# Replace the hand-spread step order with a cost-model list scheduler, and make the expert sums a step of their own

A Trainium2 kernel in raw Bass, reviewed for correctness before it was run.

## The reference

~~~python
import numpy as np
import jax
import jax.numpy as jnp
def _softmax(x, axis=-1):
    return jax.nn.softmax(x, axis=axis)
def _gelu(x):
    return jax.nn.gelu(x, approximate=True)
def _silu(x):
    return jax.nn.silu(x)
def _sigmoid(x):
    return jax.nn.sigmoid(x)
def _layernorm(x, axis=-1, eps=1e-05):
    m = jnp.mean(x, axis=axis, keepdims=True)
    v = jnp.var(x, axis=axis, keepdims=True)
    return (x - m) / jnp.sqrt(v + eps)
def _scatter_add(tgt, idx, src, axis=0):
    return tgt.at[idx].add(src)
def _segment_sum(src, seg, n):
    return jax.ops.segment_sum(src, seg, n)
kernel_name = 'mk_decoder_preln_d1_seqx_r8_4b6805'
def setup_inputs(seed: int=0):
    np.random.seed(seed)
    _w = jnp.asarray
    def _rec_inputs():
        import jax
        import jax.numpy as jnp
        _rk = jax.random.key(seed)
        x = 7.22e-05 + 1 * jax.random.normal(jax.random.fold_in(_rk, 1), (4, 512, 128), jnp.float32)
        _lenS = 512 - jax.random.randint(jax.random.fold_in(_rk, 7), (4,), 0, max(1, 512 // 4) + 1, jnp.int32)
        _lenS2 = 77 - jax.random.randint(jax.random.fold_in(_rk, 8), (4,), 0, max(1, 77 // 4) + 1, jnp.int32)
        _ctx_1024P = jax.random.normal(jax.random.fold_in(_rk, 11), (4, 16, 128), jnp.float32)
        _ctx_1024c = jax.random.dirichlet(jax.random.fold_in(_rk, 511), 0.3 * jnp.ones((16,), jnp.float32), (4, 77))
        _ctx_1024t = jnp.einsum('bsk,bkd->bsd', _ctx_1024c, _ctx_1024P)
        _ctx_1024t = _ctx_1024t * jax.lax.rsqrt(jnp.mean(jnp.square(_ctx_1024t)) + 1e-12) * 0.953939
        ctx_1024 = 4.13588e-05 + 0.999923 * (_ctx_1024t + 0.3 * jax.random.normal(jax.random.fold_in(_rk, 611), (4, 77, 128), jnp.float32))
        _validS = jnp.arange(512)[None, :] < _lenS[:, None]
        _validS2 = jnp.arange(77)[None, :] < _lenS2[:, None]
        _causal = jnp.tril(jnp.ones((512, 512), dtype=bool))
        mask_Bx1x1xS2_bk0 = jnp.logical_not(jnp.broadcast_to(_validS2[:, None, None, :], (4, 1, 1, 77)))
        return (x, ctx_1024, mask_Bx1x1xS2_bk0)
    x, ctx_1024, mask_Bx1x1xS2_bk0 = _rec_inputs()
    def _L0_attn_setup():
        import jax, jax.numpy as jnp
        import numpy as np
        B, T, C = (2, 256, 128)
        N = 16
        D = C // N
        key = jax.random.key(seed)
        ks = jax.random.split(key, 5)
        s = 1.0 / np.sqrt(C)
        return {'x': jax.random.normal(ks[0], (B, T, C), dtype=jnp.float32), 'Wq': jax.random.normal(ks[1], (C, C), dtype=jnp.float32) * s, 'bq': jnp.zeros((C,), dtype=jnp.float32), 'Wk': jax.random.normal(ks[2], (C, C), dtype=jnp.float32) * s, 'bk': jnp.zeros((C,), dtype=jnp.float32), 'Wv': jax.random.normal(ks[3], (C, C), dtype=jnp.float32) * s, 'bv': jnp.zeros((C,), dtype=jnp.float32), 'Wp': jax.random.normal(ks[4], (C, C), dtype=jnp.float32) * s, 'bp': jnp.zeros((C,), dtype=jnp.float32)}
    _L0_attn_all = _L0_attn_setup()
    _L0_attn_in = {k: v for k, v in _L0_attn_all.items() if k in ('Wq', 'bq', 'Wk', 'bk', 'Wv', 'bv', 'Wp', 'bp')}
    del _L0_attn_all
    def _L0_xattn_setup():
        import jax, jax.numpy as jnp
        import numpy as np
        B, S, D, H = (4, 256, 128, 16)
        DH = D // H
        def _split_heads(x):
            b, s, _ = x.shape
            return x.reshape(b, s, H, DH).transpose(0, 2, 1, 3)
        key = jax.random.key(seed)
        ks = jax.random.split(key, 8)
        scale = 1.0 / np.sqrt(D)
        return {'query': jax.random.normal(ks[0], (B, S, D), jnp.float32), 'key': jax.random.normal(ks[1], (B, S, D), jnp.float32), 'value': jax.random.normal(ks[2], (B, S, D), jnp.float32), 'mask': jax.random.randint(ks[3], (B, 1, 1, S), 0, 2).astype(jnp.bool_), 'Wq': jax.random.normal(ks[4], (D, D), jnp.float32) * scale, 'Wk': jax.random.normal(ks[5], (D, D), jnp.float32) * scale, 'Wv': jax.random.normal(ks[6], (D, D), jnp.float32) * scale, 'Wo': jax.random.normal(ks[7], (D, D), jnp.float32) * scale}
    _L0_xattn_all = _L0_xattn_setup()
    _L0_xattn_in = {k: v for k, v in _L0_xattn_all.items() if k in ('Wq', 'Wk', 'Wv', 'Wo')}
    del _L0_xattn_all
    def _L0_ffn_setup():
        import jax, jax.numpy as jnp
        import numpy as np
        B, S, D, E, K = (4, 256, 128, 8, 2)
        EPS, W_THRES, TEMP = (0.0001, 0.1, 1.0)
        key = jax.random.key(seed)
        k1, k2, k3, k4, k5 = jax.random.split(key, 5)
        x = jax.random.normal(k1, (B, S, D), dtype=jnp.float32)
        gate_W = jax.random.normal(k2, (D, E), dtype=jnp.float32) * 0.02
        gate_b = jnp.zeros((E,), dtype=jnp.float32)
        expert_W = jax.random.normal(k3, (E, D, D), dtype=jnp.float32) * 0.02
        expert_b = jnp.zeros((E, D), dtype=jnp.float32)
        return {'x': x, 'gate_W': gate_W, 'gate_b': gate_b, 'expert_W': expert_W, 'expert_b': expert_b}
    _L0_ffn_all = _L0_ffn_setup()
    _L0_ffn_in = {k: v for k, v in _L0_ffn_all.items() if k in ('gate_W', 'gate_b', 'expert_W', 'expert_b')}
    del _L0_ffn_all
    return {'x': x, 'ctx_1024': ctx_1024, 'mask_Bx1x1xS2_bk0': mask_Bx1x1xS2_bk0, 'L0_attn_Wq': _L0_attn_in['Wq'], 'L0_attn_bq': _L0_attn_in['bq'], 'L0_attn_Wk': _L0_attn_in['Wk'], 'L0_attn_bk': _L0_attn_in['bk'], 'L0_attn_Wv': _L0_attn_in['Wv'], 'L0_attn_bv': _L0_attn_in['bv'], 'L0_attn_Wp': _L0_attn_in['Wp'], 'L0_attn_bp': _L0_attn_in['bp'], 'L0_xattn_Wq': _L0_xattn_in['Wq'], 'L0_xattn_Wk': _L0_xattn_in['Wk'], 'L0_xattn_Wv': _L0_xattn_in['Wv'], 'L0_xattn_Wo': _L0_xattn_in['Wo'], 'L0_ffn_gate_W': _L0_ffn_in['gate_W'], 'L0_ffn_gate_b': _L0_ffn_in['gate_b'], 'L0_ffn_expert_W': _L0_ffn_in['expert_W'], 'L0_ffn_expert_b': _L0_ffn_in['expert_b']}
def reference(x, ctx_1024, mask_Bx1x1xS2_bk0, L0_attn_Wq, L0_attn_bq, L0_attn_Wk, L0_attn_bk, L0_attn_Wv, L0_attn_bv, L0_attn_Wp, L0_attn_bp, L0_xattn_Wq, L0_xattn_Wk, L0_xattn_Wv, L0_xattn_Wo, L0_ffn_gate_W, L0_ffn_gate_b, L0_ffn_expert_W, L0_ffn_expert_b):
    import jax
    import jax.numpy as jnp
    def _L0_attn_ref(x, Wq, bq, Wk, bk, Wv, bv, Wp, bp):
        import jax, jax.numpy as jnp
        import numpy as np
        B, T, C = (2, 256, 128)
        N = 16
        D = C // N
        Bx, Tx, Cx = x.shape
        q = (x @ Wq + bq).reshape(Bx, Tx, N, D).transpose(0, 2, 1, 3)
        k = (x @ Wk + bk).reshape(Bx, Tx, N, D).transpose(0, 2, 1, 3)
        v = (x @ Wv + bv).reshape(Bx, Tx, N, D).transpose(0, 2, 1, 3)
        scores = jnp.einsum('bntd,bnsd->bnts', q, k) / jnp.sqrt(jnp.float32(D))
        causal = jnp.tril(jnp.ones((Tx, Tx), dtype=bool))
        scores = jnp.where(causal[None, None], scores, -jnp.inf)
        attn = jax.nn.softmax(scores, axis=-1)
        out = jnp.einsum('bnts,bnsd->bntd', attn, v)
        out = out.transpose(0, 2, 1, 3).reshape(Bx, Tx, Cx)
        return out @ Wp + bp
    def _L0_xattn_ref(query, key, value, mask, Wq, Wk, Wv, Wo):
        import jax, jax.numpy as jnp
        import numpy as np
        B, S, D, H = (4, 256, 128, 16)
        DH = D // H
        def _split_heads(x):
            b, s, _ = x.shape
            return x.reshape(b, s, H, DH).transpose(0, 2, 1, 3)
        q = _split_heads(query @ Wq.T)
        k = _split_heads(key @ Wk.T)
        v = _split_heads(value @ Wv.T)
        scores = jnp.einsum('bhqd,bhkd->bhqk', q, k) / np.sqrt(DH).astype(np.float32)
        scores = jnp.where(mask, jnp.float32(-1000000000.0), scores)
        attn = jax.nn.softmax(scores, axis=-1)
        ctx = jnp.einsum('bhqk,bhkd->bhqd', attn, v)
        ctx = ctx.transpose(0, 2, 1, 3).reshape(query.shape[0], -1, H * DH)
        return ctx @ Wo.T
    def _L0_ffn_ref(x, gate_W, gate_b, expert_W, expert_b):
        import jax, jax.numpy as jnp
        import numpy as np
        B, S, D, E, K = (4, 256, 128, 8, 2)
        EPS, W_THRES, TEMP = (0.0001, 0.1, 1.0)
        scores = jnp.maximum((x @ gate_W + gate_b) / TEMP, EPS)
        p = jax.nn.softmax(scores, axis=-1)
        _, topk_idx = jax.lax.top_k(p, K)
        topk_mask = jax.nn.one_hot(topk_idx, E, dtype=p.dtype).sum(-2) > 0
        w = jnp.maximum(p, W_THRES)
        w_gather = jnp.take_along_axis(w, topk_idx, axis=-1)
        total = jax.lax.stop_gradient(w_gather.sum(-1, keepdims=True))
        w = w / total
        comb = jnp.where(topk_mask, w, jnp.zeros_like(w))
        y = jnp.einsum('bsd,edf->bsef', x, expert_W) + expert_b
        out = jnp.einsum('bsef,bse->bsf', y, comb) / K
        return out
    x = x + _L0_attn_ref(_layernorm(x, axis=-1), L0_attn_Wq, L0_attn_bq, L0_attn_Wk, L0_attn_bk, L0_attn_Wv, L0_attn_bv, L0_attn_Wp, L0_attn_bp)
    x = x + _L0_xattn_ref(_layernorm(x, axis=-1), ctx_1024, ctx_1024, mask_Bx1x1xS2_bk0, L0_xattn_Wq, L0_xattn_Wk, L0_xattn_Wv, L0_xattn_Wo)
    x = x + _L0_ffn_ref(_layernorm(x, axis=-1), L0_ffn_gate_W, L0_ffn_gate_b, L0_ffn_expert_W, L0_ffn_expert_b)
    return x
_drawn_inputs = setup_inputs
def setup_inputs(seed=0):
    import zlib
    import numpy as np
    out = dict(_drawn_inputs(seed))
    spreads = {'L0_attn_bq': (0.0, 0.519),
     'L0_attn_bk': (0.0, 0.8),
     'L0_attn_bv': (0.0, 0.1),
     'L0_attn_bp': (0.0, 0.1),
     'L0_ffn_gate_b': (0.0, 0.1),
     'L0_ffn_expert_b': (0.0, 0.27)}
    factors = {}
    for name, (base, spread) in spreads.items():
        noise = np.random.default_rng([zlib.crc32(name.encode()), seed]).standard_normal(out[name].shape)
        drawn = base * np.exp(spread * noise) if base else spread * noise
        out[name] = jnp.asarray(drawn.astype(out[name].dtype))
    for name, factor in factors.items():
        out[name] = (out[name] * factor).astype(out[name].dtype)
    return out
~~~

## The kernel before

This version passed the check below.

Parts that the change does not touch are left out, as marked.

~~~python
from contextlib import ExitStack
import numpy as np
import concourse.bass as bass
from concourse import mybir
F32 = mybir.dt.float32
BF16 = mybir.dt.bfloat16
U8 = mybir.dt.uint8
ALU = mybir.AluOpType
ACT = mybir.ActivationFunctionType
X_AXIS = mybir.AxisListType.X
B, S, D, H, E = 4, 512, 128, 16, 8
DH = D // H
S2 = 77
T = S // 128
PAIRS = H // 2
SCALE = float(1.0 / np.sqrt(np.float32(DH)))
MASKED = -1.0e9
FUTURE = -3.0e38
FLOOR, LEAST_WEIGHT, TOP_K = 1e-4, 0.1, 2
LN_EPS = 1e-5
VW = DH + 1
SLOT_ROWS = 6 * DH
MAX_ROW, ROWS = 96, 102
MASK_ROW, XMAX_ROW, XROWS = 96, 99, 105
Q_PARTS = (0, 0, 0, 1, 1, 2)
K_PARTS = (0, 1, 2, 0, 1, 0)
STACK_DMAS = 2 * len(Q_PARTS)
PEAKS = ([(0, [(p, None) for p in (2 * i, 2 * i + 1)]) for i in range(2)]
         + [(1, [(p, None)]) for p in range(4)]
         + [(t, [(p, s)]) for t in (2, 3) for p in range(4) for s in range(2)])
XPEAKS = [(t, h, n) for t in range(T) for h, n in ((0, 6), (6, 5), (11, 5))]
SCORES = ([[(0, j, 0)] for j in range(4)]
          + [[(0, j, 3), (128, j, 1)] for j in range(4)]
          + [[(0, j, 2), (256, j + 1, 2)] for j in (0, 2)])
PLACE = {(kt, j): (u, col) for u, unit in enumerate(SCORES) for col, j, kt in unit}
VALUES = [((0,), 1), ((1, 3), 3), ((2,), 4)]
XPROBS = 6
UNITS = 3
SUMMED_BY_DVE = ((B - 1, 1), (B - 1, 3))
TAKES = {"turn_x": 1.2, "ln_stats": 2.5, "ln_norm": 1.2, "project_q": 2, "project_k": 2, "split_q": 2,
         "project_v": 1, "split_k": 8, "turn_mix": 1.2, "add_attention": 1.8, "project_xq": 2.2, "split_xq": 11,
         "split_xpeaks": 1, "turn_xpeaks": 5, "xvalues": 1.2, "xmix": 1.2, "gate": 1, "choose": 4.5,
         "turn_gate": 1, "expert_bias": 1, "split_peaks": 1, "context_keys": 3, "split_context": 3}
def spread(items, lo, hi):
    takes = [TAKES.get(kind, 0.6) for kind, _, _ in items]
    return [(lo + (hi - lo) * (sum(takes[:i]) + 0.3) / sum(takes), x) for i, x in enumerate(items)]
def middle(items):
    takes = [TAKES.get(kind, 0.6) for kind, _, _ in items]
    return next(i for i in range(len(items)) if 2 * sum(takes[:i]) >= sum(takes))
def plan():
    def norm(b, n):
        return [("ln_stats", b, n)] * (b == 0 or n > 0) + [("ln_norm", b, n), ("turn_x", b, n)]
    def prepare(b):
        return norm(b, 0) + [("project_q", b, 0), ("project_k", b, 0), ("split_q", b, 0), ("project_v", b, 0),
                             ("split_k", b, 0)]
    def peaks(b, f):
        return [("peak", b, (f, u)) for u in range(len(PEAKS))] + [("split_peaks", b, f), ("turn_peaks", b, f)]
    def attend(b, f):
        out, late = [], []
        for g in (2 * f, 2 * f + 1):
            s = [("scores", b, (g, u)) for u in range(len(SCORES))]
            v = [("values", b, (g, v)) for v in range(3)]
            out += s[0:3] + late + s[3:6] + [v[0]] + s[6:] + [v[1]]
            late = [v[2], ("take_mix", b, g), ("mix", b, g)]
        out += late
        return out
    def cross(b):
        out = [("turn_mix", b, 0), ("add_attention", b, 0)] + norm(b, 1) + [("project_xq", b, 0), ("split_xq", b, 0)]
        out += [("xpeak", b, u) for u in range(len(XPEAKS))] + [("split_xpeaks", b, 0), ("turn_xpeaks", b, 0)]
        for g in range(4):
            out += [("xscores", b, h) for h in range(4 * g + 2 * (g > 0), min(4 * g + 6, H))]
            out += [("xvalues", b, g), ("xmix", b, g)]
        return out + [("turn_mix", b, 1), ("add_attention", b, 1)]
    def experts(b):
        out = norm(b, 2) + [("gate", b, 0), ("choose", b, 0)] + [("expert", b, u) for u in range(UNITS)]
        out += [("turn_gate", b, 0), ("expert_bias", b, 0)]
        return out + [("expert", b, u) for u in range(UNITS, 2 * T)] + [("store", b, 0)]
    context = [("context_keys", 0, 0), ("split_context", 0, 0)] + [("context_values", b, 0) for b in range(B)]
    steps = prepare(0) + [("ln_stats", b, 0) for b in range(1, B)] + context + peaks(0, 0)
    for b in range(B):
        tail = cross(b - 1) if b else []
        if 0 < b < B - 1:
            tail += experts(b - 1)
        half = middle(tail) if tail else 0
        first = spread(attend(b, 0), 0, 1) + spread(peaks(b, 1), 0, 0.8)
        second = spread(attend(b, 1), 0, 1)
        if b + 1 < B:
            first += spread(prepare(b + 1), 0, 0.8)
            second += spread(peaks(b + 1, 0), 0, 0.8)
        if tail:
            first += spread(tail[:half], 0, 1)
            second += spread(tail[half:], 0, 1)
        for part in (first, second):
            steps += [x for _, x in sorted(part, key=lambda y: y[0])]
    last = cross(B - 1)
    gap = last.index(("split_xq", B - 1, 0)) + 1
    return steps + last[:gap] + experts(B - 2) + last[gap:] + experts(B - 1)
SCHEDULE = plan()
def uses(*kinds):
    return {x: n + 1 for n, x in enumerate(x for x in SCHEDULE if x[0] in kinds)}
MISC = uses("context_keys", "context_values", "turn_x", "project_q", "project_k", "project_v", "turn_peaks", "mix", "turn_mix",
            "add_attention", "project_xq", "turn_xpeaks", "xvalues", "xmix", "gate", "turn_gate", "expert_bias")
UNIT = uses("scores", "xscores", "expert")
PEAK = uses("peak", "xpeak")
MIX = uses("take_mix")
STATS = uses("ln_stats")
NORM = uses("ln_norm")
NORMS = list(NORM)
MISC_OF_ACT = ("turn_x", "project_q", "project_k", "project_xq", "turn_peaks", "turn_xpeaks", "turn_mix",
               "turn_gate", "xvalues", "context_values")
MISC_OF_DVE = ("context_keys", "project_v", "mix", "xmix", "add_attention", "gate", "expert_bias")
def decoder_layer(nc, x, ctx_t, mask, wq, bq, wk, bk, wv, bv, wp, bp, xwq, xwk, xwv, xwo,
                  gate_w, gate_b, expert_w, expert_b, out):
    with ExitStack() as stack:
        def sb(name, shape, dt=F32):
            return stack.enter_context(nc.sbuf_tensor(name, shape, dt))
        def psum(name, shape):
            return stack.enter_context(nc.psum_tensor(name, shape, F32))
        def sem(name):
            return stack.enter_context(nc.semaphore(name))
        peak_ps = psum("peak_ps", [128, 2, 512])
        unit_ps = psum("unit_ps", [128, UNITS, 512])
        mix_ps = psum("mix_ps", [128, 512])
        misc_banks = psum("misc_banks", [128, 2, 512])
        wq_s, wk_s, wv_s, wp_s, xwq_s, xwk_s, xwv_s, xwo_s = (
            sb(n, [D, D]) for n in ("wq_s", "wk_s", "wv_s", "wp_s", "xwq_s", "xwk_s", "xwv_s", "xwo_s"))
        bq_s, bk_s = sb("bq_s", [D, 1]), sb("bk_s", [D, 1])
        bv_s, bp_s = sb("bv_s", [128, D]), sb("bp_s", [128, D])
        gate_w_s, gate_b_s = sb("gate_w_s", [D, E]), sb("gate_b_s", [128, E])
        expert_w_s = sb("expert_w_s", [D, E, D])
        expert_b_s = sb("expert_b_s", [T * E, T, D])
        ctx_s = sb("ctx_s", [D, B * S2])
        mask_s = sb("mask_s", [128, B * S2], U8)
        ident = sb("ident", [128, 128])
        ident_b = sb("ident_b", [128, 128], BF16)
        causal = sb("causal", [128, 4, 128], BF16)
        ones_b = sb("ones_b", [128, 512], BF16)
# ... lines 138 to 211 left out
        FIRST = [(wq_s[:], wq), (bq_s[:], bq), (wk_s[:], wk), (bk_s[:], bk), (wv_s[:], wv),
                 (bv_s[:], bv.partition_broadcast(128))]
        REST = [(xwk_s[:], xwk), (ctx_s[:], ctx_t), (mask_s[:], mask.partition_broadcast(128)), (xwv_s[:], xwv),
# ... lines 215 to 217 left out
        N_REST = len(REST)
        CLEARED = ["minus_half", "ident", "k_stack", "causal", "v_s", "xk_stack", "xv_s", "expert_b_s",
                   "rank"]
        N_XK = STACK_DMAS + 3 + 6
        def wait_cleared(eng, name):
            eng.wait_ge(cleared, CLEARED.index(name) + 1)
        PROJECTED = {"project_q": "q", "project_k": "k", "project_xq": "x"}
        SPLIT = {"split_q": "q", "split_k": "k", "split_xq": "x"}
# ... lines 226 to 229 left out
        def wait_unit_taken(eng, step):
            eng.wait_ge(unit_taken[UNIT[step] % UNITS], (UNIT[step] + UNITS - 1) // UNITS)
        def summed_by_pool(n):
            return sum(divmod(m, T) not in SUMMED_BY_DVE for m in range(n))
# ... lines 234 to 238 left out
        def _(sp):
            for b in range(B):
                sp.dma_start(state[:, b], x[b].rearrange("(t p) d -> p t d", p=128)).then_inc(x_loaded[b], 16)
                if b == 0:
                    for dst, src in FIRST:
# ... lines 244 to 247 left out
            def stack_free(b):
                if b >= 2:
                    sp.wait_ge(values_done, 12 * (b - 1))
            def copy_parts(n, nth, order, rows, cols, done):
                for part, ready in enumerate((high_ready[n], middle_ready[n], low_ready[n])):
                    sp.wait_ge(ready, nth)
                    for i in range(len(order)):
                        if order[i] == part:
                            for s in range(2):
                                sp.dma_start(rows(SLOT_ROWS * s + DH * i, s),
                                             parts[n][64 * s:64 * s + 64, part, 0:cols]).then_inc(done, 16)
            for step in SCHEDULE:
                kind, b, k = step
# ... lines 261 to 294 left out
                elif kind == "split_xq":
                    if b >= 1:
                        sp.wait_ge(misc_full, MISC[("xvalues", b - 1, 3)])
                    copy_parts("x", b + 2, Q_PARTS, lambda r, s: xq_stack[r:r + DH], S, stacked["x"][b % 2])
                elif kind == "turn_peaks":
                    wait_misc_taken(sp, MISC[step])
                    for s in range(2):
                        r = MAX_ROW + 3 * s
                        sp.dma_start(q_stack[r:r + 3, b % 2, 4 * k:4 * k + 4],
                                     peaks_t[12 * s:12 * s + 12, k]).then_inc(max_stacked[k], 16)
                elif kind == "turn_xpeaks":
                    wait_misc_taken(sp, MISC[step])
                    for s in range(2):
                        r = XMAX_ROW + 3 * s
                        sp.dma_start(xq_stack[r:r + 3], xpeaks_t[24 * s:24 * s + 24, :]).then_inc(xmax_stacked, 16)
                elif kind == "store":
                    sp.wait_ge(y_summed, summed_by_pool(T * (b + 1)))
                    if b == B - 1:
                        sp.wait_ge(y_summed_by_dve, len(SUMMED_BY_DVE))
                    sp.dma_start(out[b].rearrange("(t p) d -> p t d", p=128), state[:, b]).then_inc(stored, 16)
            sp.wait_ge(stored, 16 * B)
        @block.gpsimd
        def _(pool):
            gp = nc.gpsimd
            chain = [0]
            def link(ins):
                chain[0] += 1
                ins.then_inc(pool_chain, 1)
                pool.wait_ge(pool_chain, chain[0])
            def clear(buffer):
                v = buffer[:] if buffer.dtype == F32 else buffer[:].bitcast(F32)
# ... lines 326 to 331 left out
            def leave_rest(n, use, cols):
                wait_misc_taken(pool, use)
                gp.tensor_tensor(full[n][:, 0:cols], full[n][:, 0:cols], parts[n][:, 0, 0:cols],
                                 ALU.subtract).then_inc(rest_ready[n], 1)
            def low_part(n, cols, nth):
                pool.wait_ge(middle_ready[n], nth)
                gp.tensor_tensor(parts[n][:, 2, 0:cols], full[n][:, 0:cols], parts[n][:, 1, 0:cols],
                                 ALU.subtract).then_inc(low_ready[n], 1)
            for step in SCHEDULE:
                kind, b, k = step
                if kind == "ln_stats":
                    n = 3 * b + k
                    pool.wait_ge(var_ready, STATS[step])
                    if n == 0:
                        wait_cleared(pool, "minus_half")
                    gp.tensor_tensor(rstd[:, n], var[:, n], minus_half[:], ALU.pow).then_inc(rstd_ready, 1)
                    if n == 0:
# ... lines 349 to 353 left out
                        link(clear(v_s))
                        gp.memset(v_s[:, :, :, :, DH:DH + 1], 1.0).then_inc(cleared, 1)
                elif kind in PROJECTED:
                    leave_rest(PROJECTED[kind], MISC[step], S)
                elif kind in SPLIT:
                    low_part(SPLIT[kind], S, b + (2 if kind == "split_xq" else 1))
                    if kind == "split_k" and b == 0:
                        clear(xk_stack).then_inc(cleared, 1)
                        gp.memset(xv_s[:, :, :, DH:DH + 1], 1.0).then_inc(cleared, 1)
                        clear(expert_b_s).then_inc(cleared, 1)
                        for e in range(E):
                            last = gp.memset(rank[:, :, e:e + 1], float(E - e))
                        last.then_inc(cleared, 1)
                elif kind == "context_keys":
                    pool.wait_ge(high_ready["x"], 1)
                    gp.tensor_tensor(full["x"][:, 0:B * S2], full["x"][:, 0:B * S2], parts["x"][:, 0, 0:B * S2],
                                     ALU.subtract).then_inc(rest_ready["x"], 1)
                elif kind == "split_context":
                    low_part("x", B * S2, 1)
                elif kind == "scores":
                    grp, u = k
                    if u % 2 == 0:
                        continue
                    wait_unit_taken(pool, step)
                    p = probs[:, grp % 2, u - 1:u + 1, :]
                    if u < 4:
                        v, pattern = p[:, :, 0:128], [[0, 2], [1, 128]]
                    elif u < 8:
                        v, pattern = p[:, :, 0:256], [[0, 2], [0, 2], [1, 128]]
                    else:
                        v, pattern = p.rearrange("p b (c q) -> p (b c) q", q=256)[:, :, 0:128], [[0, 4], [1, 128]]
                    gp.affine_select(out=v, in_=v, compare_op=ALU.is_ge, fill=0.0, base=0, pattern=pattern,
                                     channel_multiplier=-1).then_inc(causal_done, 1)
                elif kind == "expert" and k % 2 and (b, k // 2) not in SUMMED_BY_DVE:
                    wait_unit_taken(pool, step)
                    t = k // 2
                    if T * b + t:
                        pool.wait_ge(y_summed, summed_by_pool(T * b + t))
                    y = yw[:, t % 2]
                    for n in (4, 2, 1):
                        link(gp.tensor_tensor(y[:, 0:n], y[:, 0:n], y[:, n:2 * n], ALU.add))
                    if t == 0:
                        wait_misc_taken(pool, MISC[("expert_bias", b, 0)])
                    gp.tensor_tensor(state[:, b, t], y[:, 0], state[:, b, t], ALU.add).then_inc(y_summed, 1)
        @block.scalar
        def _(act):
            ac = nc.scalar
            for step in SCHEDULE:
                kind, b, k = step
                if kind in MISC_OF_ACT:
                    act.wait_ge(misc_full, MISC[step])
                    misc, taken = misc_banks[:, MISC[step] % 2], misc_taken[MISC[step] % 2]
                if kind == "context_keys":
                    wait_misc_taken(act, MISC[step])
                    ac.copy(parts["x"][:, 0, 0:B * S2], full["x"][:, 0:B * S2]).then_inc(high_ready["x"], 1)
                elif kind == "split_context":
                    act.wait_ge(rest_ready["x"], 1)
                    ac.copy(parts["x"][:, 1, 0:B * S2], full["x"][:, 0:B * S2]).then_inc(middle_ready["x"], 1)
                elif kind == "context_values":
                    if b == 0:
                        wait_cleared(act, "xv_s")
                    ac.copy(xv_s[0:S2, b, :, 0:DH], misc[0:S2, 0:D].rearrange("p (h d) -> p h d", h=H)
                            ).then_inc(taken, 1)
                elif kind == "turn_x":
                    ac.copy(normed_t[k][:], misc).then_inc(taken, 1)
                elif kind in PROJECTED:
                    n = PROJECTED[kind]
                    if n == "x":
                        if b == 0:
                            act.wait_ge(xk_stacked, 16 * N_XK)
                        else:
                            act.wait_ge(stacked["x"][(b - 1) % 2], 16 * STACK_DMAS * ((b + 1) // 2))
                    else:
                        if b == 0:
                            act.wait_ge(first_loaded, 16 * len(FIRST))
                    if n != "x" and b:
                        act.wait_ge(stacked[n][(b - 1) % 2], 16 * STACK_DMAS * ((b + 1) // 2))
                    if n == "x":
                        ac.copy(parts[n][:, 0], misc).then_inc(high_ready[n], 1)
# ... lines 433 to 437 left out
                elif kind in SPLIT:
                    n = SPLIT[kind]
                    act.wait_ge(rest_ready[n], b + (2 if n == "x" else 1))
                    ac.copy(parts[n][:, 1], full[n][:]).then_inc(middle_ready[n], 1)
                elif kind == "turn_peaks":
                    if b:
                        act.wait_ge(max_stacked[k], 32 * b)
                    ac.copy(peaks_t[:, k], misc[0:24, 0:256].bitcast(BF16)).then_inc(taken, 1)
                elif kind == "turn_xpeaks":
                    if b:
                        act.wait_ge(xmax_stacked, 32 * b)
                    ac.copy(xpeaks_t[:], misc[0:48, 0:256].bitcast(BF16)).then_inc(taken, 1)
                elif kind == "scores":
                    grp, u = k
                    act.wait_ge(unit_full, UNIT[step])
                    n = 4 * b + grp
                    if n >= 2:
                        act.wait_ge(values_done, 3 * (n - 1))
                        act.wait_ge(causal_done, 5 * (n - 1))
                    ac.activation(probs[:, grp % 2, u, :], unit_bank(step), ACT.Exp,
                                  scale=SCALE).then_inc(unit_taken[UNIT[step] % UNITS], 1)
                elif kind == "xscores":
                    act.wait_ge(unit_full, UNIT[step])
                    n = H * b + k
                    if n >= XPROBS:
                        act.wait_ge(misc_full, MISC[("xvalues", *divmod((n - XPROBS) // 4, 4))])
                    ac.activation(xprobs[0:S2, n % XPROBS, :], unit_bank(step)[0:S2], ACT.Exp, scale=SCALE
                                  ).then_inc(unit_taken[UNIT[step] % UNITS], 1)
                elif kind == "take_mix":
                    act.wait_ge(values_done, 3 * (4 * b + k + 1))
                    if k or b:
                        act.wait_ge(misc_full, MISC[("mix", b, k - 1) if k else ("mix", b - 1, 3)])
                    ac.copy(mix_t[:, 0], mix_ps[:]).then_inc(mix_taken, 1)
                elif kind == "xvalues":
# ... lines 472 to 474 left out
                elif kind == "choose":
                    act.wait_ge(shifted_ready, b + 1)
                    ac.activation(g["exp"][:], g["shifted"][:], ACT.Exp).then_inc(exp_ready, 1)
                elif kind == "turn_gate":
                    ac.copy(comb_t[:], misc[0:T * E, 0:128]).then_inc(taken, 1)
        @block.vector
        def _(dve):
            ve = nc.vector
            chain = [0]
            def link(ins):
                chain[0] += 1
                ins.then_inc(dve_chain, 1)
                dve.wait_ge(dve_chain, chain[0])
            for step in SCHEDULE:
                kind, b, k = step
                if kind in MISC_OF_DVE:
                    dve.wait_ge(misc_full, MISC[step])
                    misc, taken = misc_banks[:, MISC[step] % 2], misc_taken[MISC[step] % 2]
                if kind == "context_keys":
                    dve.wait_ge(rest_loaded, 16 * N_REST)
                    wait_cleared(dve, "rank")
                    ve.tensor_scalar(keep[:], mask_s[:], -1.0, 1.0, ALU.mult, ALU.add)
                    link(ve.tensor_scalar(neg[:], mask_s[:], MASKED, None, ALU.mult))
# ... lines 498 to 502 left out
                elif kind == "ln_stats":
                    n = 3 * b + k
                    if k == 0:
                        dve.wait_ge(x_loaded[b], 16)
                    for t in range(T):
                        last = ve.bn_stats(stats[:, n, t], state[:, b, t])
# ... lines 509 to 511 left out
                    link(last)
                    ve.tensor_scalar(var[:, n], moments[:, n, :, 1], LN_EPS, None, ALU.add).then_inc(var_ready, 1)
                elif kind == "ln_norm":
                    n = 3 * b + k
                    i = NORM[step]
                    dve.wait_ge(rstd_ready, STATS[("ln_stats", b, k)])
                    if i > 2:
                        dve.wait_ge(misc_full, MISC[("turn_x", *NORMS[i - 3][1:])])
                    for t in range(T):
                        last = ve.tensor_scalar(normed[:, i % 2, t], state[:, b, t], moments[:, n, t, 0:1],
# ... lines 522 to 527 left out
                elif kind == "project_v":
                    if b == 0:
                        dve.wait_ge(first_loaded, 16 * len(FIRST))
                        wait_cleared(dve, "v_s")
                    if b >= 2:
                        dve.wait_ge(values_done, 12 * (b - 1))
                    ve.tensor_tensor(v_s[:, b % 2, :, :, 0:DH], misc.rearrange("p (t h d) -> p t h d", t=T, h=H),
                                     bv_s[:].rearrange("p (h d) -> p h d", h=H).unsqueeze(1).broadcast_to([128, T, H, DH]),
                                     ALU.add).then_inc(taken, 1)
                elif kind == "peak":
                    f, u = k
# ... lines 539 to 542 left out
                    dst = peaks[:, f, t].rearrange("p a s -> p (a s)")[:, 2 * p0 + (s0 or 0):2 * p0 + (s0 or 0) + n]
                    dve.wait_ge(peak_full, PEAK[step])
                    ve.tensor_reduce(dst, peak_bank(step)[:, 0:n * width].rearrange("p (h k) -> p h k", h=n),
                                     X_AXIS, ALU.max, negate=True).then_inc(peak_taken, 1)
                elif kind == "xpeak":
                    t, h, n = XPEAKS[k]
                    dve.wait_ge(peak_full, PEAK[step])
                    ve.tensor_reduce(xpeaks[:, t].rearrange("p a s -> p (a s)")[:, h:h + n],
                                     peak_bank(step)[:, 0:n * S2].rearrange("p (h k) -> p h k", h=n),
                                     X_AXIS, ALU.max, negate=True).then_inc(peak_taken, 1)
                elif kind in ("split_peaks", "split_xpeaks"):
                    if kind == "split_peaks":
# ... lines 555 to 561 left out
                    part = [dst[:, :, :, i, :].rearrange("p t s a -> p t a s") for i in range(3)]
                    dve.wait_ge(peak_taken, PEAK[last_peak])
                    if b:
                        dve.wait_ge(misc_full, MISC[prior])
                    link(ve.tensor_copy(part[0], src))
                    link(ve.tensor_tensor(left, src, part[0], ALU.subtract))
                    link(ve.tensor_copy(part[1], left))
                    ve.tensor_tensor(part[2], left, part[1], ALU.subtract).then_inc(done, 1)
                elif kind in ("mix", "xmix"):
                    i = int(kind == "xmix")
                    ps = misc.rearrange("p (t j c) -> p t j c", t=T, j=4)
                    if k == 0 and b:
                        dve.wait_ge(misc_full, MISC[("turn_mix", b - 1, i)])
                    link(ve.reciprocal(share[:, i], ps[:, :, :, DH]))
                    ve.tensor_tensor(mixed[:, i, :, 32 * k:32 * k + 32].rearrange("p t (j d) -> p t j d", j=4),
                                     ps[:, :, :, 0:DH], share[:, i].unsqueeze(3).broadcast_to([128, T, 4, DH]),
                                     ALU.mult).then_inc(taken, 1)
                elif kind == "add_attention":
                    st = state[:, b].rearrange("p t d -> p (t d)")
                    if k == 0:
                        link(ve.tensor_tensor(state[:, b], state[:, b], bp_s[:].unsqueeze(1).broadcast_to([128, T, D]),
                                              ALU.add))
                    ve.tensor_tensor(st, misc, st, ALU.add).then_inc(taken, 1)
                    wait_misc_taken(dve, MISC[step])
                elif kind == "expert_bias":
                    st = state[:, b].rearrange("p t d -> p (t d)")
                    ve.tensor_tensor(st, misc, st, ALU.add).then_inc(taken, 1)
                elif kind == "gate":
                    link(ve.tensor_tensor(g["scores"][:], misc[:, 0:T * E].rearrange("p (t e) -> p t e", t=T),
                                          gate_b_s[:].unsqueeze(1).broadcast_to([128, T, E]), ALU.add))
                    ve.tensor_scalar(g["scores"][:], g["scores"][:], FLOOR, None, ALU.max).then_inc(taken, 1)
                    wait_misc_taken(dve, MISC[step])
                    link(ve.tensor_reduce(g1["max"][:], g["scores"][:], X_AXIS, ALU.max))
                    ve.tensor_tensor(g["shifted"][:], g["scores"][:], wide(g1["max"]), ALU.subtract
                                     ).then_inc(shifted_ready, 1)
                elif kind == "choose":
                    dve.wait_ge(exp_ready, b + 1)
                    if b:
                        dve.wait_ge(misc_full, MISC[("turn_gate", b - 1, 0)])
                    link(ve.tensor_reduce(g1["sum"][:], g["exp"][:], X_AXIS, ALU.add))
                    link(ve.reciprocal(g1["inv"][:], g1["sum"][:]))
                    link(ve.tensor_tensor(g["p"][:], g["exp"][:], wide(g1["inv"]), ALU.mult))
                    for p, top, tied, ranked, best, one in (
                            ("p", "top", "tied", "ranked", "best", "first"),
                            ("left", "top2", "tied2", "ranked2", "best2", "second")):
                        link(ve.tensor_reduce(g1[top][:], g[p][:], X_AXIS, ALU.max))
                        link(ve.tensor_tensor(g[tied][:], g[p][:], wide(g1[top]), ALU.is_ge))
                        link(ve.tensor_tensor(g[ranked][:], g[tied][:], rank[:], ALU.mult))
                        link(ve.tensor_reduce(g1[best][:], g[ranked][:], X_AXIS, ALU.max))
                        link(ve.tensor_tensor(g[one][:], g[ranked][:], wide(g1[best]), ALU.is_ge))
                        if p == "p":
                            link(ve.scalar_tensor_tensor(out=g["left"][:], in0=g["first"][:], scalar=-4.0,
                                                         in1=g["p"][:], op0=ALU.mult, op1=ALU.add))
                    link(ve.tensor_tensor(g["chosen"][:], g["first"][:], g["second"][:], ALU.add))
                    link(ve.tensor_scalar(g["floored"][:], g["p"][:], LEAST_WEIGHT, None, ALU.max))
                    link(ve.tensor_tensor(g["kept"][:], g["floored"][:], g["chosen"][:], ALU.mult))
                    link(ve.tensor_reduce(g1["total"][:], g["kept"][:], X_AXIS, ALU.add))
                    link(ve.reciprocal(g1["inv_total"][:], g1["total"][:]))
                    ve.scalar_tensor_tensor(out=g["comb"][:], in0=g["kept"][:], scalar=1.0 / TOP_K,
                                            in1=wide(g1["inv_total"]), op0=ALU.mult, op1=ALU.mult
                                            ).then_inc(comb_ready, 1)
                    dve.wait_ge(comb_ready, b + 1)
                elif kind == "expert":
                    dve.wait_ge(unit_full, UNIT[step])
                    t, half = divmod(k, 2)
                    n = T * b + t
                    if n >= 2:
                        dve.wait_ge(y_summed, summed_by_pool(n - 1))
                    ve.tensor_tensor(yw[:, t % 2, 4 * half:4 * half + 4], unit_bank(step).rearrange("p (e d) -> p e d", d=D),
                                     g["comb"][:, t, 4 * half:4 * half + 4].unsqueeze(2).broadcast_to([128, E // 2, D]),
                                     ALU.mult).then_inc(unit_taken[UNIT[step] % UNITS], 1)
                    if half and (b, t) in SUMMED_BY_DVE:
                        wait_unit_taken(dve, step)
                        link(ve.tensor_reduce(y_total[:], yw[:, t % 2].rearrange("p e d -> p d e"), X_AXIS, ALU.add))
                        ve.tensor_tensor(state[:, b, t], y_total[:], state[:, b, t], ALU.add
                                         ).then_inc(y_summed_by_dve, 1)
        @block.tensor
        def _(pe):
            te = nc.tensor
            def misc_bank(use):
                return misc_banks[:, use % 2]
            def misc_free(use):
                if use > 2:
                    wait_misc_taken(pe, use - 2)
            def unit_free(step):
                n = UNIT[step]
                if n > UNITS:
                    pe.wait_ge(unit_taken[n % UNITS], (n - 1) // UNITS)
            def peak_free(step):
                if PEAK[step] > 2:
                    pe.wait_ge(peak_taken, PEAK[step] - 2)
            def product(weight, moving, use, tiles=False):
                misc_free(use)
                misc = misc_bank(use)
                if not tiles:
                    last = te.matmul(misc, weight[:], moving, start=True, stop=True)
                else:
                    cols = weight.shape[-1]
                    for t in range(T):
                        last = te.matmul(misc[:, cols * t:cols * t + cols], moving[:, 128 * t:128 * t + 128],
                                         weight[:], start=True, stop=True)
                last.then_inc(misc_full, 1)
            for step in SCHEDULE:
                kind, b, k = step
                use = MISC.get(step, 0)
                misc = misc_bank(use)
                if kind == "context_keys":
                    pe.wait_ge(rest_loaded, 16 * N_REST)
                    misc_free(use)
# ... lines 671 to 684 left out
                elif kind == "project_q":
                    wait_misc_taken(pe, MISC[("turn_x", b, 0)])
                    if b == 0:
                        pe.wait_ge(first_loaded, 16 * len(FIRST))
                    product(wq_s, normed_t[0][:], use)
                elif kind == "project_k":
# ... lines 691 to 693 left out
                elif kind == "project_xq":
                    wait_misc_taken(pe, MISC[("turn_x", b, 1)])
                    product(xwq_s, normed_t[1][:], use)
                elif kind == "gate":
                    wait_misc_taken(pe, MISC[("turn_x", b, 2)])
                    product(gate_w_s, normed_t[2], use, tiles=True)
                elif kind == "peak":
# ... lines 701 to 735 left out
                elif kind in ("turn_peaks", "turn_xpeaks"):
                    self_attention = kind == "turn_peaks"
                    src = peak_parts[:, k] if self_attention else xpeak_parts[:]
                    rows = 24 if self_attention else 48
                    pe.wait_ge(peaks_split if self_attention else xpeaks_split, 2 * b + k + 1 if self_attention else b + 1)
                    misc_free(use)
                    for t in range(T):
# ... lines 743 to 760 left out
                elif kind == "values":
# ... lines 762 to 764 left out
                    if v == 0:
                        if MIX[("take_mix", b, grp)] > 1:
                            pe.wait_ge(mix_taken, MIX[("take_mix", b, grp)] - 1)
                        wait_misc_taken(pe, MISC[("project_v", b, 0)])
                    for kt in tiles:
                        for j in range(4):
# ... lines 771 to 781 left out
                elif kind == "xvalues":
                    for h in range(4 * k, 4 * k + 4):
                        wait_unit_taken(pe, ("xscores", b, h))
                    misc_free(use)
                    for j in range(4):
# ... lines 787 to 789 left out
                elif kind in ("mix", "xmix"):
                    i = int(kind == "xmix")
                    if i:
                        wait_misc_taken(pe, MISC[("xvalues", b, k)])
                    else:
                        pe.wait_ge(mix_taken, MIX[("take_mix", b, k)])
# ... lines 796 to 828 left out
def kernel(**inputs):
# ... lines 830 to 849 left out
    args = [nc.dram_tensor(f"in_{k}", v.shape, mybir.dt.from_np(v.dtype), kind="ExternalInput").ap()
            for k, v in arrays.items()]
    out = nc.dram_tensor("out", (B, S, D), F32, kind="ExternalOutput").ap()
# ... lines 853 to 857 left out
~~~

## The change

All five engines walk one shared list, `SCHEDULE`. The change builds that list by simulating five ordered chains (cross, prepare, peaks, attend, experts) against estimated engine times, delays and PSUM-ring availability, always issuing the step that can start earliest. `needs` states the dependencies between chains. The sum over experts becomes its own step, `sum_experts`, so that it can be placed independently of the expert products.

~~~diff
--- before.py
+++ after.py
@@ -36,73 +36,150 @@
 VALUES = [((0,), 1), ((1, 3), 3), ((2,), 4)]
 XPROBS = 6
 UNITS = 3
 SUMMED_BY_DVE = ((B - 1, 1), (B - 1, 3))
-TAKES = {"turn_x": 1.2, "ln_stats": 2.5, "ln_norm": 1.2, "project_q": 2, "project_k": 2, "split_q": 2,
-         "project_v": 1, "split_k": 8, "turn_mix": 1.2, "add_attention": 1.8, "project_xq": 2.2, "split_xq": 11,
-         "split_xpeaks": 1, "turn_xpeaks": 5, "xvalues": 1.2, "xmix": 1.2, "gate": 1, "choose": 4.5,
-         "turn_gate": 1, "expert_bias": 1, "split_peaks": 1, "context_keys": 3, "split_context": 3}
-def spread(items, lo, hi):
-    takes = [TAKES.get(kind, 0.6) for kind, _, _ in items]
-    return [(lo + (hi - lo) * (sum(takes[:i]) + 0.3) / sum(takes), x) for i, x in enumerate(items)]
-def middle(items):
-    takes = [TAKES.get(kind, 0.6) for kind, _, _ in items]
-    return next(i for i in range(len(items)) if 2 * sum(takes[:i]) >= sum(takes))
-def plan():
+COSTS = {
+    "ln_stats": (0, "dve", 1.5, 1.6), "ln_norm": (0, "dve", 1.1, 0.1), "turn_x": (0.45, "act", 0.5, 0.1),
+    "project_q": (0.9, "act", 1.0, None), "project_k": (0.9, "act", 1.0, None), "project_v": (0.9, "dve", 0.6, None),
+    "project_xq": (0.9, "act", 1.0, 1.2), "split_q": (0, "act", 0.5, None), "split_k": (0, "act", 0.5, None),
+    "split_xq": (0, "act", 0.5, 0),
+    "peak": (0.3, "dve", 0.63, None), "split_peaks": (0, "dve", 0.7, 0.1), "turn_peaks": (0.25, "act", 0.3, 0),
+    "xpeak": (0.25, "dve", 0.6, None), "split_xpeaks": (0, "dve", 0.7, 0.1), "turn_xpeaks": (0.25, "act", 0.3, 0),
+    "scores": (0.27, "act", 0.5, None), "values": (0.9, None, 0, None), "take_mix": (0, "act", 0.5, 0.1),
+    "mix": (0.45, "dve", 0.6, None), "turn_mix": (0.45, "act", 0.5, 0.1), "add_attention": (0.9, "dve", 0.9, 0.1),
+    "xscores": (0.22, "act", 0.5, None), "xvalues": (0.95, "act", 0.5, None), "xmix": (0.45, "dve", 0.6, None),
+    "gate": (0.1, "dve", 0.8, 0.2), "choose": (0, "dve", 3.5, None), "turn_gate": (0.1, "act", 0.3, 0.1),
+    "expert_bias": (0.9, "dve", 0.6, None), "expert": (0.9, "dve", 0.6, None), "sum_experts": (0, "pool", 2.6, None),
+    "context_keys": (0.5, "dve", 2.5, 1.5), "split_context": (0, "act", 0.5, None),
+    "context_values": (0.3, "act", 0.3, None), "store": (0, None, 0, None)}
+REST_DELAY, K_DELAY, XQ_DELAY, MAX_DELAY, XMAX_DELAY, CAUSAL_DELAY = 1.2, 9, 8, 4.5, 4.5, 1.6
+VALUES_AFTER = (5, 9, 12)
+ORDER = ("cross", "prepare", "peaks", "attend", "experts")
+def chains():
     def norm(b, n):
         return [("ln_stats", b, n)] * (b == 0 or n > 0) + [("ln_norm", b, n), ("turn_x", b, n)]
-    def prepare(b):
-        return norm(b, 0) + [("project_q", b, 0), ("project_k", b, 0), ("split_q", b, 0), ("project_v", b, 0),
-                             ("split_k", b, 0)]
-    def peaks(b, f):
-        return [("peak", b, (f, u)) for u in range(len(PEAKS))] + [("split_peaks", b, f), ("turn_peaks", b, f)]
-    def attend(b, f):
-        out, late = [], []
-        for g in (2 * f, 2 * f + 1):
-            s = [("scores", b, (g, u)) for u in range(len(SCORES))]
-            v = [("values", b, (g, v)) for v in range(3)]
-            out += s[0:3] + late + s[3:6] + [v[0]] + s[6:] + [v[1]]
-            late = [v[2], ("take_mix", b, g), ("mix", b, g)]
-        out += late
-        return out
-    def cross(b):
-        out = [("turn_mix", b, 0), ("add_attention", b, 0)] + norm(b, 1) + [("project_xq", b, 0), ("split_xq", b, 0)]
-        out += [("xpeak", b, u) for u in range(len(XPEAKS))] + [("split_xpeaks", b, 0), ("turn_xpeaks", b, 0)]
+    c = {name: [] for name in ORDER}
+    for b in range(B):
+        c["prepare"] += norm(b, 0) + [("project_q", b, 0), ("project_k", b, 0), ("split_q", b, 0),
+                                      ("project_v", b, 0), ("split_k", b, 0)]
+        if b == 0:
+            c["prepare"] += [("ln_stats", n, 0) for n in range(1, B)]
+            c["prepare"] += [("context_keys", 0, 0), ("split_context", 0, 0)]
+            c["prepare"] += [("context_values", n, 0) for n in range(B)]
+        for f in range(2):
+            c["peaks"] += [("peak", b, (f, u)) for u in range(len(PEAKS))]
+            c["peaks"] += [("split_peaks", b, f), ("turn_peaks", b, f)]
+        x = [("turn_mix", b, 0), ("add_attention", b, 0)] + norm(b, 1) + [("project_xq", b, 0), ("split_xq", b, 0)]
+        x += [("xpeak", b, u) for u in range(len(XPEAKS))] + [("split_xpeaks", b, 0), ("turn_xpeaks", b, 0)]
+        x += [("xscores", b, h) for h in range(6)]
         for g in range(4):
-            out += [("xscores", b, h) for h in range(4 * g + 2 * (g > 0), min(4 * g + 6, H))]
-            out += [("xvalues", b, g), ("xmix", b, g)]
-        return out + [("turn_mix", b, 1), ("add_attention", b, 1)]
-    def experts(b):
-        out = norm(b, 2) + [("gate", b, 0), ("choose", b, 0)] + [("expert", b, u) for u in range(UNITS)]
-        out += [("turn_gate", b, 0), ("expert_bias", b, 0)]
-        return out + [("expert", b, u) for u in range(UNITS, 2 * T)] + [("store", b, 0)]
-    context = [("context_keys", 0, 0), ("split_context", 0, 0)] + [("context_values", b, 0) for b in range(B)]
-    steps = prepare(0) + [("ln_stats", b, 0) for b in range(1, B)] + context + peaks(0, 0)
-    for b in range(B):
-        tail = cross(b - 1) if b else []
-        if 0 < b < B - 1:
-            tail += experts(b - 1)
-        half = middle(tail) if tail else 0
-        first = spread(attend(b, 0), 0, 1) + spread(peaks(b, 1), 0, 0.8)
-        second = spread(attend(b, 1), 0, 1)
-        if b + 1 < B:
-            first += spread(prepare(b + 1), 0, 0.8)
-            second += spread(peaks(b + 1, 0), 0, 0.8)
-        if tail:
-            first += spread(tail[:half], 0, 1)
-            second += spread(tail[half:], 0, 1)
-        for part in (first, second):
-            steps += [x for _, x in sorted(part, key=lambda y: y[0])]
-    last = cross(B - 1)
-    gap = last.index(("split_xq", B - 1, 0)) + 1
-    return steps + last[:gap] + experts(B - 2) + last[gap:] + experts(B - 1)
+            x += [("xvalues", b, g)] + [("xscores", b, h) for h in (4 * g + 6, 4 * g + 7) if h < H]
+            x += [("xmix", b, g)] + [("xscores", b, h) for h in (4 * g + 8, 4 * g + 9) if h < H]
+        c["cross"] += x + [("turn_mix", b, 1), ("add_attention", b, 1)]
+        c["experts"] += norm(b, 2) + [("gate", b, 0), ("choose", b, 0)] + [("expert", b, u) for u in range(UNITS)]
+        c["experts"] += [("turn_gate", b, 0), ("expert_bias", b, 0), ("sum_experts", b, 0)]
+        for u in range(UNITS, 2 * T):
+            c["experts"] += [("expert", b, u)] + [("sum_experts", b, u // 2)] * (u % 2)
+        c["experts"] += [("store", b, 0)]
+    places = []
+    for n in range(4 * B):
+        b, g = divmod(n, 4)
+        places += [(10 * n + u, 0, ("scores", b, (g, u))) for u in range(len(SCORES))]
+        places += [(10 * n + after, v + 1, ("values", b, (g, v))) for v, after in enumerate(VALUES_AFTER)]
+        places += [(10 * n + VALUES_AFTER[-1] + i, 4, (kind, b, g)) for i, kind in enumerate(("take_mix", "mix"))]
+    c["attend"] = [x for *_, x in sorted(places, key=lambda y: y[:2])]
+    return c
+def needs(step):
+    kind, b, k = step
+    if kind == "ln_norm" and k == 0:
+        return [(("ln_stats", b, 0), 1.6)] + ([(("values", b - 2, (3, 2)), 0)] if b >= 2 else [])
+    if kind in ("split_q", "split_k"):
+        return [(("project" + kind[5:], b, 0), REST_DELAY)]
+    if kind == "peak" and k == (0, 0):
+        return [(("split_k", b, 0), K_DELAY)]
+    if kind == "xpeak" and k == 0:
+        return [(("split_xq", b, 0), XQ_DELAY), (("split_context", 0, 0), 12)]
+    if kind == "scores" and k[0] % 2 == 0 and k[1] == 0:
+        return [(("turn_peaks", b, k[0] // 2), MAX_DELAY)]
+    if kind == "xscores" and k == 0:
+        return [(("turn_xpeaks", b, 0), XMAX_DELAY)]
+    if kind == "values":
+        g, v = k
+        last = [(("take_mix", *divmod(4 * b + g - 1, 4)), 0)] if v == 0 and 4 * b + g else []
+        return [(("scores", b, (g, min(2 * VALUES[v][1] + 1, 9))), CAUSAL_DELAY)] + last
+    if kind == "xvalues":
+        return [(("xscores", b, 4 * k + 3), 0.1)]
+    if kind in ("mix", "xmix") and k == 0 and b:
+        return [(("turn_mix", b - 1, int(kind == "xmix")), 0)] + ([(("xvalues", b, 0), 0.1)] if kind == "xmix" else [])
+    if kind == "xmix":
+        return [(("xvalues", b, k), 0.1)]
+    if kind == "turn_mix":
+        return [(("xmix" if k else "mix", b, 3), 0.1)]
+    if kind == "ln_stats" and k == 2:
+        return [(("add_attention", b, 1), 0.1)]
+    if kind == "turn_gate":
+        return [(("choose", b, 0), 0.1)]
+    return []
+def plan():
+    left = {name: list(steps) for name, steps in chains().items()}
+    ready = dict.fromkeys(ORDER, 0.0)
+    free = dict.fromkeys(("pe", "act", "dve", "pool"), 0.0)
+    banks = {"misc": [0.0] * 2, "unit": [0.0] * UNITS, "peak": [0.0] * 2}
+    done, turned, norms, steps = {}, set(), [], []
+    while any(left.values()):
+        best = None
+        for rank, name in enumerate(ORDER):
+            if not left[name]:
+                continue
+            step = left[name][0]
+            kind = step[0]
+            pe, engine, busy, _ = COSTS[kind]
+            if any(x not in done for x, _ in needs(step)):
+                continue
+            if kind == "ln_norm" and len(norms) > 1 and norms[-2] not in turned:
+                continue
+            start = max([ready[name]] + [done[x] + delay for x, delay in needs(step)])
+            ring = ring_of(kind)
+            if ring:
+                start = max(start, min(banks[ring]))
+            start = max(start, free["pe"])
+            if best is None or start < best[0]:
+                best = (start, name, step, ring)
+        start, name, step, ring = best
+        kind, b, k = step
+        pe, engine, busy, then = COSTS[kind]
+        left[name].pop(0)
+        steps.append(step)
+        end = start + pe
+        if pe:
+            free["pe"] = end
+        finish = end
+        if engine:
+            finish = max(end, free[engine]) + busy
+            free[engine] = finish
+        done[step] = finish
+        if ring:
+            banks[ring].remove(min(banks[ring]))
+            banks[ring].append(finish)
+        ready[name] = end if then is None else finish + then
+        if kind == "ln_norm":
+            norms.append((b, k))
+        elif kind == "turn_x":
+            turned.add((b, k))
+    return steps
+MISC_KINDS = ("context_keys", "context_values", "turn_x", "project_q", "project_k", "project_v", "turn_peaks",
+              "mix", "turn_mix", "add_attention", "project_xq", "turn_xpeaks", "xvalues", "xmix", "gate",
+              "turn_gate", "expert_bias")
+UNIT_KINDS, PEAK_KINDS = ("scores", "xscores", "expert"), ("peak", "xpeak")
+def ring_of(kind):
+    return next((ring for ring, kinds in (("misc", MISC_KINDS), ("unit", UNIT_KINDS), ("peak", PEAK_KINDS))
+                 if kind in kinds), None)
 SCHEDULE = plan()
 def uses(*kinds):
     return {x: n + 1 for n, x in enumerate(x for x in SCHEDULE if x[0] in kinds)}
-MISC = uses("context_keys", "context_values", "turn_x", "project_q", "project_k", "project_v", "turn_peaks", "mix", "turn_mix",
-            "add_attention", "project_xq", "turn_xpeaks", "xvalues", "xmix", "gate", "turn_gate", "expert_bias")
-UNIT = uses("scores", "xscores", "expert")
-PEAK = uses("peak", "xpeak")
+MISC = uses(*MISC_KINDS)
+UNIT = uses(*UNIT_KINDS)
+PEAK = uses(*PEAK_KINDS)
 MIX = uses("take_mix")
 STATS = uses("ln_stats")
 NORM = uses("ln_norm")
 NORMS = list(NORM)
@@ -383,11 +460,12 @@
                     else:
                         v, pattern = p.rearrange("p b (c q) -> p (b c) q", q=256)[:, :, 0:128], [[0, 4], [1, 128]]
                     gp.affine_select(out=v, in_=v, compare_op=ALU.is_ge, fill=0.0, base=0, pattern=pattern,
                                      channel_multiplier=-1).then_inc(causal_done, 1)
-                elif kind == "expert" and k % 2 and (b, k // 2) not in SUMMED_BY_DVE:
-                    wait_unit_taken(pool, step)
-                    t = k // 2
+                elif kind == "sum_experts" and (b, k) not in SUMMED_BY_DVE:
+                    t = k
+                    wait_unit_taken(pool, ("expert", b, 2 * t))
+                    wait_unit_taken(pool, ("expert", b, 2 * t + 1))
                     if T * b + t:
                         pool.wait_ge(y_summed, summed_by_pool(T * b + t))
                     y = yw[:, t % 2]
                     for n in (4, 2, 1):
@@ -629,13 +707,14 @@
                         dve.wait_ge(y_summed, summed_by_pool(n - 1))
                     ve.tensor_tensor(yw[:, t % 2, 4 * half:4 * half + 4], unit_bank(step).rearrange("p (e d) -> p e d", d=D),
                                      g["comb"][:, t, 4 * half:4 * half + 4].unsqueeze(2).broadcast_to([128, E // 2, D]),
                                      ALU.mult).then_inc(unit_taken[UNIT[step] % UNITS], 1)
-                    if half and (b, t) in SUMMED_BY_DVE:
-                        wait_unit_taken(dve, step)
-                        link(ve.tensor_reduce(y_total[:], yw[:, t % 2].rearrange("p e d -> p d e"), X_AXIS, ALU.add))
-                        ve.tensor_tensor(state[:, b, t], y_total[:], state[:, b, t], ALU.add
-                                         ).then_inc(y_summed_by_dve, 1)
+                elif kind == "sum_experts" and (b, k) in SUMMED_BY_DVE:
+                    wait_unit_taken(dve, ("expert", b, 2 * k))
+                    wait_unit_taken(dve, ("expert", b, 2 * k + 1))
+                    link(ve.tensor_reduce(y_total[:], yw[:, k % 2].rearrange("p e d -> p d e"), X_AXIS, ALU.add))
+                    ve.tensor_tensor(state[:, b, k], y_total[:], state[:, b, k], ALU.add
+                                     ).then_inc(y_summed_by_dve, 1)
         @block.tensor
         def _(pe):
             te = nc.tensor
             def misc_bank(use):
~~~

## The check

The check is the build for the chip, then a run in the instruction-level simulator with its race detector on. The run must end, and the outputs must be finite and agree with the reference within bounds. The ways it can end:

A. it passes
B. a data race: two accesses to the same memory (SBUF, PSUM or DRAM) that nothing orders, a PSUM bank conflict among them
C. a semaphore race: a wait that different increments can meet, or an increment or clear that is not ordered with a wait and can change what the wait sees
D. deadlock or hang: instructions wait on each other for ever, whether the build finds the cycle, the simulator stops, or the run times out
E. NaN or inf turns up in an output or on the way
F. wrong values: finite, but they differ from the reference by more than the check allows
G. a read of memory that was never written or still holds another tile's data, or an access out of bounds
H. the build refuses the kernel: no space, an operand or instruction that the hardware rules do not allow, or a check of the builder such as low-precision accumulation
I. the chip stops the program with an error

## The review, before the run

Each engine runs its steps in `SCHEDULE` order, and ring indices (`MISC`, `UNIT`, `PEAK`, `NORM`, `STATS`) are recomputed from it. If every wait names an earlier step, or acyclic work of the same step, there is no deadlock. The risk is a wait or buffer reuse whose provider used to come first and now may not.

**Waits that cross chains**
- `stack_free` and `project_v` wait for `values_done` of 12(b-1). `needs` holds `ln_norm(b,0)` behind `values(b-2,(3,2))`, the last values step of that batch.
- `ln_norm` number i waits for the `turn_x` of norm i-2. The planner's `norms[-2] not in turned` is that norm, and `len(norms) > 1` equals i > 2.
- `mix(b,0)` waits for `turn_mix(b-1,0)`, which is in `needs`. `xmix(b,0)` is covered by its chain and by `needs`.
- Scores need `turn_peaks`, peaks need `split_k`, `turn_mix` needs mix 3, and `ln_stats(b,2)` needs `add_attention(b,1)`. All are listed.

**Attend order.** For group n, values sit at 10n+5, 10n+9 and 10n+12, after score units 5 and 9 and the next group's unit 2. They need units 3, 7 and 9. `take_mix(n-1)` at 10n+2 and `mix(n-1)` at 10n+3 precede `values(n,0)`. The `probs` reuse wait, 3(n-1), is met at 10(n-1)+2, before 10n. The last values of batch b-1 now follow the first scores of b. That makes no cycle, because `prepare(b)` needs only batch b-2.

**Cross order.** `xprobs` has six slots. Heads 6 to 9 need `xvalues` 0, heads 10 to 13 need `xvalues` 1, and 14 and 15 need `xvalues` 2. Each precedes its heads. `xvalues(g)` reads heads up to 4g+3, all issued by then. `xq_stack` is single, but cross chains are serial and `split_xq` waits for `xvalues(b-1,3)`.

**Expert sums.** Pool waits for both products of a tile, then for `expert_bias` at t = 0, which the chain puts earlier. Product n waits for sums through n-2. The latest is `sum(b,0)` before expert 4, and `sum(b-1,3)` before expert 2. Pool makes 14 sums and DVE makes two. `yw` slot 1 passes from tile 13 to 15 inside DVE with `link(...)` between. State after `expert_bias` is ordered by `wait_unit_taken` and that link.

**Rings.** PE waits for use n-2 or n-3 before refilling a misc, peak or unit bank, and takers increment once per use. A later increment cannot overtake an earlier one on the same bank. `max_stacked` and `stacked` are likewise gated by ACT's waits before the next batch's DMAs.

**Planner.** Every kind has a cost, no step repeats, and `ring_of` is defined before the call. Some chain always has a runnable head: a blocked `mix(b,0)` waits on a cross chain that does not need it.

**Least trusted place.** Some old orderings now rest on simulated time. `split_k(0)` finishes at 9.95, so the first peak starts at 18.95. `context_keys` becomes ready at 19.25, so one peak now precedes the context, where formerly all followed it. The peak path still inherits the initial Pool clears: they precede the low parts of k on Pool, sp waits for `low_ready`, and the matmul presumably waits for the stack DMAs in an omitted line.

`project_xq(0)` and `add_attention(0,0)` have no explicit need on the context. They come after 40 score units, past about 50, against about 25 for the context, so `xk_stacked` and `rest_loaded` are satisfied in order.

Same-engine reuse such as `share` between two `xmix` steps of a batch is ordered through the misc ring: PE waits in `misc_free` for the earlier step's `taken`, and DVE waits for the later `misc_full` before it writes `share` again.

Arithmetic and shapes do not change.

A 81%, B 6%, C 2%, D 6%, E 1%, F 2%, G 1%, H 1%, I 0%.

Forecast: A

## The result

The version passed the check.

## Which parts matter

Each of these was run through the same check:

- the change without its part at lines 387 to 389 (from `elif kind == "expert" and k % 2 and (b, k // 2) not in SUMMED_BY_DVE:`) of the kernel before: deadlocked ("DeadlockException: Deadlock detected! / simulate(): machine quiescent with 58 timeline(s) still parked — deadlock: /   core 0 I-1595: parked on SemWait { wait: SyncWait { sync_type: semaphore, id: 117, ant_name: Some("unit_full"), wait_mode: sem_ge_imm, wait_value: Some(194), wait_reg: None }, receive_overhead_ns: 4 }")
- the change without its part at lines 633 to 637 (from `if half and (b, t) in SUMMED_BY_DVE:`) of the kernel before: passed the check

## Why

**One rule keeps the order live.** All engines walk `SCHEDULE`, so a list is free of deadlock if every wait is met by work of earlier steps, or by acyclic work of the waiter's own step. A wait on a later step is safe only if the awaited work does not depend on anything that the waiting engine has still to do. The planner gets most of this from the fixed order within each chain and from `needs`: it refuses a step until the providers listed there are in `done`.

**Expert sums, the one place decided by runs.** The chain order is expert 0, 1, 2, `turn_gate`, `expert_bias`, then `("sum_experts", b, 0)`. On Pool, the sum of tile 0 does `wait_misc_taken(pool, MISC[("expert_bias", b, 0)])`. With the new step, that wait comes after `expert_bias` in the list.

With lines 387 to 389 left as before, Pool sums tile 0 at `("expert", b, 1)`, which lies ahead of `expert_bias`. Pool then stands still until PE and DVE have passed `expert_bias`. Any Pool work listed in between, such as an `affine_select`, an `rstd` or a low part, is held behind it. If anything that `expert_bias` has to wait for, on PE, ACT or DVE, needs that work, the ring closes.

That build deadlocked, with an instruction parked on `unit_full` at 194. Only ACT's scores and xscores and DVE's expert branch wait on that semaphore in the printed code. Which Pool work closes the ring is not printed.

Tiles 1 to 3 do not differ in this way. Their sum step follows the odd product directly in the chain, and those odd products come after `expert_bias`. The old hand-spread order had the same forward wait and passed, so the fault would lie in the new merge together with the old Pool branch.

**The DVE sums.** Lines 633 to 637 kept as before still passed. `SUMMED_BY_DVE` holds only tiles 1 and 3 of the last batch. Their odd products are experts 3 and 7, both behind `expert_bias`, and the products and the sum share one engine. Moving this part was not needed for the check.

**Counts on `yw`.** Product n waits for `summed_by_pool(n - 1)`. For tile 14 that is 13, which includes tile 12, the last user of the slot. For tile 15 it is also 13, because tile 13 is a DVE sum. That reuse is ordered on DVE by `link(ve.tensor_reduce(y_total[:], ...` before the next product. The last store waits for 14 Pool sums and two DVE sums.

**Buffers shared by two batches.** `project_v` waits for `values_done` of 12(b-1). `needs` puts `ln_norm(b, 0)` after `values(b - 2, (3, 2))`, so those values are listed first. Dropping that entry could put a DVE wait ahead of the matmuls it needs (not run).

**`probs`.** Scores of group n wait for 3(n-1) values. The last values of group n-2 sit at 10n-8, before the first scores at 10n. The values themselves sit after units 5, 9 and, for the third, the next group's unit 2, while they need units 3, 7 and 9. A third entry of `VALUES_AFTER` below 9 would put a values step ahead of its own scores; `needs` would then block that chain for good and leave `best` as None (not run).

**`normed`.** `norms[-2] not in turned` matches the DVE wait on `NORMS[i - 3]`.

**Not settled.** No entry of `needs` was removed in a run. No run shown gives a time for the new order.

## On a chip

The simulator pass leaves open whether the estimates in `COSTS` match a chip, so whether the new order is faster there is not shown; this rests on nothing shown. The Trainium skill's PSUM page says that two engines in one bank and quadrant at once raise an error on the chip. The semaphore waits in the code, those on the rings and on `mix_ps`, are what must prevent that, and no chip run is shown.

## The review in hindsight

The forecast was right. The step that the runs bear out is "Pool waits for both products of a tile, then for `expert_bias` at t = 0, which the chain puts earlier". Keeping the old Pool branch under the new list deadlocked.

The review listed that as one safe line among many and did not say what the separate step buys. It did not place the old Pool wait at expert 1 against `expert_bias` in the new order, which would have shown a forward wait.

Its least trusted place, the first peak listed ahead of the context, was worked out correctly from the costs, and the passing run gave no complaint there. The DVE half of the move, which it treated alike, turned out not to be needed.

## What to carry to other kernels

When a new scheduler replaces a hand-made order, list every wait that names another step and check that the step comes earlier in the merged list. An engine that waits on a later step holds back all its own work in between, and an order that tolerated this before may not after a reshuffle: the old Pool branch passed with the old order and deadlocked with the new one. Give work that depends on a later step its own place in the list, after that step.
